# A change to a kernel

A Trainium2 kernel in Tile. Each change is traced through the code before it is run; then its result is given, and at the end why.

## The inputs

From the reference program:

~~~python
kernel_name = 'mk_adj_preln_d4_adj_64_1405c8'
~~~

The reference program's inputs, by name, type and shape:

~~~text
x: float32 [8, 2048, 64]
adj: float32 [2048, 2048]
L0_gnn_embedding: float32 [2048, 16]
L0_gnn_weight: float32 [16, 3, 64, 64]
L0_gnn_bias: float32 [16, 64]
L1_gnn_intervention_value: float32 [1, 64]
L1_gnn_W1: float32 [64, 128]
L1_gnn_b1: float32 [64]
L1_gnn_W2: float32 [64, 64]
L1_gnn_b2: float32 [64]
L2_gnn_w_nl: float32 [64, 2]
L2_gnn_b_nl: float32 [64]
L2_gnn_w_out: float32 [64, 64]
L2_gnn_b_out: float32 [64]
L3_gnn_a: float32 [128, 1]
~~~

## The kernel

This version passes the check below. Parts that the changes do not touch are left out, as marked.

~~~python
from contextlib import ExitStack, nullcontext
import concourse.bass as bass
import concourse.tile as tile
from concourse import mybir
from concourse.masks import make_identity
from concourse._compat import with_exitstack
F32 = mybir.dt.float32
F32R = mybir.dt.float32r
BF16 = mybir.dt.bfloat16
I32 = mybir.dt.int32
U8 = mybir.dt.uint8
U16 = mybir.dt.uint16
# ... lines 13 to 18 left out
INV_SQRT2 = 2.0 ** -0.5
KR, QE, CAP = 80.0, 50.0, 26.0
def kernel_body(tc: tile.TileContext, *args):
    nc = tc.nc
    with tc.tile_pool(name="flagp", bufs=1) as flagp:
        flag = flagp.tile([1, 1], I32, name="flag")
        last = uniform_path(tc, flag, *args)
# ... lines 26 to 50 left out
):
    nc = tc.nc
    P = 128
    B, N, C = x.shape
    NP = B // 2
    NCH = N // P
    NB = N // 512
    D, K = weight.shape[0], weight.shape[1]
    DG = 512 // C
    G2 = 2 * NCH
    dram = ctx.enter_context(tc.tile_pool(name="dram", bufs=1, space=bass.MemoryType.DRAM))
    pro, prx = ExitStack(), ExitStack()
    psums = [pro.enter_context(tc.tile_pool(name="psump", bufs=1, space=bass.MemoryType.PSUM))]
    consts = ctx.enter_context(tc.tile_pool(name="consts", bufs=1))
# ... lines 65 to 75 stand in the diff
        dram.tile([NB, 2, P, 512], U16, name=f"hp{layer}_{p}") for p in range(NP)
    ] for layer in range(2)]
    def bank(tag, name):
        return psums[-1].tile([P, 512], F32, tag=tag, name=name)
    def keep_warm(tag, times):
        warm = bank(tag, "warm")
        for _ in range(times):
            nc.tensor.matmul(warm[:, :P], ones, ones, start=True, stop=True)
    def block(tag, name, bufs):
        return work.tile([P, 4, 2 * C], F32, tag=tag, name=name, bufs=bufs)
# ... lines 86 to 95 left out
    def part(nb):
        return slice(4 * nb, 4 * nb + 4)
    def rows_of(a, m):
        return a.rearrange("(b p t) n -> b t p n", p=P, t=4)[m // 4, m % 4]
# ... lines 100 to 103 left out
    def nodes(acc):
        return acc.rearrange("p j f -> p (j f)").rearrange("p (e j c) -> p j e c", e=2, c=C)
    def load_x(layer, p, nb, queue=nc.sync):
        acc = block("acc", f"acc_{layer}_{p}_{nb}", 2)
        fill_x(acc, layer, p, nb, queue)
        return acc
    def fill_x(acc, layer, p, nb, queue=nc.sync):
        if layer == 0:
# ... lines 112 to 118 stand in the diff
        return t.bitcast(U16)
    def store_planes(h, layer, p, nb):
        pl = bits(block("sq", f"pl_{layer}_{p}_{nb}", 1).rearrange("p t f -> p (t f)"))
        hv = bits(h.rearrange("p t f -> p (t f)")).rearrange("p (q s) -> p s q", s=2)
        pl = pl.rearrange("p (s q) -> p s q", s=2)
        for s in range(2):
            nc.scalar.copy(pl[:, s], hv[:, s])
        nc.gpsimd.dma_start(hp[layer][p][nb].rearrange("s p q -> p s q"), pl)
    splits = []
    def split_next():
# ... lines 129 to 135 stand in the diff
                pt[:, s],
                hp[layer][p][nb, s].rearrange("p (t f) -> (p t) f", t=4),
                transpose=True,
            )
        return pt
    def join_planes(pt, out):
        ov = bits(out).rearrange("f (t n s) -> f s t n", t=4, s=2)
        for s in range(2):
            nc.scalar.copy(ov[:, s], pt[:, s].rearrange("f (n t) -> f t n", t=4))
        return out
    def load_crow(nb, name, tag="crow"):
        t = work.tile([P, 512], F32, tag=tag, name=f"crow_{name}", bufs=2)
        nc.sync.dma_start(t, crowD[:, nb * 512:(nb + 1) * 512].to_broadcast([P, 512]))
        return t
# ... lines 150 to 157 left out
    squares, lows, stored, products = [], [], [], []
    ahead = []
# ... lines 160 to 163 left out
        nc.vector.tensor_reduce(each(mean), nodes(xt), axis=AX.X, op=ALU.add)
# ... lines 165 to 178 left out
        powers.append(nc.gpsimd.tensor_tensor(rstd, var, mhalf, op=ALU.pow))
# ... lines 180 to 186 left out
    def norm_relu(xt, name, done, out_=None):
        n = norm_stages(xt, name, done, out_)
        next(n)
        pending.append([n, 2])
    def go_on():
        with tc.issue_after(ahead.pop().ins) if ahead else nullcontext():
            for e in list(pending):
                next(e[0])
                e[1] -= 1
                if e[1] == 0:
                    pending.remove(e)
        if lastp:
            split_next()
        ahead.clear()
        if later:
            later.pop(0)()
    def all_done():
        while pending:
# ... lines 205 to 212 stand in the diff
        copies.append(nc.scalar.copy(Hv, src))
        def rest():
            lows.append(nc.vector.tensor_tensor(Lv, src, Hv.bitcast(F32), op=ALU.subtract))
        rest() if later is None else later.append(rest)
        return Hq, Lq
    def scaled(ps, out, crow):
        crow, to = (a.rearrange("p (t q) -> p t q", t=4) for a in (crow, out))
# ... lines 220 to 224 left out
    def product(hl, nb, name, out, crow, fill={}, tag="mm"):
        ps = bank(tag, f"bv_{name}")
        chunks(ps, hl, nb, range(NCH), fill)
        return scaled(ps, out, crow)
    def chunks(ps, hl, nb, ms, fill={}):
# ... lines 230 to 236 stand in the diff
                fill[m]()
    def transposed(src, name):
        pt = psums[-1].tile([P, 4, P], F32, tag="tr", name=f"pt_{name}")
        for t in range(4):
            nc.tensor.transpose(pt[:, t, :], src(t), ident)
        return pt
    def to_feat(h, out, name):
        pt = transposed(lambda t: h[:, t, :], name)
        nc.scalar.copy(out, pt.rearrange("p t n -> p (t n)"))
# ... lines 246 to 255 stand in the diff
                also(z)
            stored.append(
# ... lines 258 to 269 stand in the diff
    x01, loads = [], []
    def load_x01(queue):
        p, nb = norm_order[len(x01)]
        nm = f"x_{p}_{nb}"
        if p == 1:
            t = term(1, nm).rearrange("p (j f) -> p j f", j=4)
        else:
            t = block("acc" if nb < 2 else "crow", nm, 2)
# ... lines 278 to 285 stand in the diff
            tensor=adj.tensor, offset=adj.offset + 4 * q * (P * N + P),
            ap=[[N, P], [P * N + P, 4], [1, P]],
        )))
    def make_cols(q):
        for t in range(4):
            nc.vector.scalar_tensor_tensor(
                dg[q][:, t, :], dg[q][:, t, :], 1.0, ident,
# ... lines 293 to 304 stand in the diff
            with tc.issue_after(order[-1].ins):
                f(i)
            order.append(loads[-1])
    def behind_a(f, made):
        with tc.issue_after(chain_a[-1].ins) if chain_a else nullcontext():
            f()
        chain_a.append(made[-1])
# ... lines 312 to 318 stand in the diff
    def make_crow(nb):
        pg = transposed(lambda t: cols[:, 4 * nb + t, :].to_broadcast([P, P]), f"c_{nb}")
        tag = "crow" if nb < 2 else "acc"
        crow = work.tile([P, 512], F32, tag=tag, name=f"crow_{nb}", bufs=2)
        nc.vector.tensor_copy(
            crow.rearrange("p (t q) -> p t q", t=4),
# ... lines 325 to 330 left out
    dg = [spare("HL"[q % 2], f"dg_{q}").rearrange("p (j n) -> p j n", j=4) for q in range(NB)]
# ... lines 332 to 359 left out
    def bias_products(last):
        for g in range(2):
# ... lines 362 to 365 left out
            nc.gpsimd.dma_start(
                biasD[:, 8 * g:8 * g + 8, :], bnb[g].rearrange("p (j c) -> p j c", c=C)
            )
# ... lines 369 to 391 stand in the diff
    def behind_v(f):
        with tc.issue_after(chain_v[-1].ins) if chain_v else nullcontext():
            f()
    def low():
        behind_v(rests.pop(0))
# ... lines 397 to 399 left out
        p, nb = norm_order[k]
# ... lines 401 to 419 left out
        stage(k, 2)
    def step(p, m, banks):
# ... lines 422 to 428 stand in the diff
    banks = [[bank(f"b{4 * p + nb}", f"bv_{p}_{nb}a") for nb in range(4 - p)] for p in range(2)]
    keep_warm("tr", 34)
    for _ in range(2):
# ... lines 432 to 436 left out
    with tc.issue_after(order[-1].ins):
        order.append(make_mask())
    for i in range(2):
# ... lines 440 to 450 stand in the diff
    low()
    stage(1, 2)
    plan = {
        1: ((row, 5), (xb, 4), (row, 6)), 2: ((xb, 5), (row, 7), (load_emb, 0)),
# ... lines 455 to 461 stand in the diff
    for m in range(NCH):
        if m == 12:
# ... lines 464 to 484 left out
        last = step(0, m, banks[0])
        if m > 0:
            with tc.issue_after(last.ins):
                last = step(1, m - 1, banks[1])
        if m > 13:
            with tc.issue_after(last.ins):
                for nb in (0, 1) if m == 14 else (2, 3):
# ... lines 492 to 513 stand in the diff
    for m in range(NCH):
        if m in (2, 7, 12):
# ... lines 516 to 533 stand in the diff
            t.rearrange("p (b c) -> p b c", b=2),
            bass.AP(tensor=src.tensor, offset=src.offset, ap=[[0, P], [0, 2], [1, C]]),
        )
# ... lines 537 to 548 stand in the diff
        col(b1[:, None], 1, "b1c", b1c)
        b2c = col(b2[:, None], 1, "b2c")
        bnl = col(b_nl[:, None], 1, "bnl")
        wn = col(w_nl, 2, "wnl")
        ws = consts.tile([P, 1], F32, name="wsum")
        raw = block("z", "wz0", 3)
# ... lines 555 to 563 left out
        ps = psums[-1].tile([P, 4, P], F32, tag="tr", name="wP")
        b2b, bnb = b2c.to_broadcast([P, P]), bnl.to_broadcast([P, P])
        pairs = ((raw[:, 2], tr[:, 0]), (raw[:, 2], tr[:, 1]), (b2b, tr[:, 1]), (bnb, tr[:, 3]))
        for i, (lhsT, rhs) in enumerate(pairs):
            nc.tensor.matmul(ps[:, i, :], lhsT, rhs, start=True, stop=True)
        nc.vector.tensor_copy(pr, ps)
        p1 = bank("tr", "wb1s")
        nc.tensor.matmul(p1[:, :1], tr[:, 0], b2c, start=True, stop=True)
# ... lines 572 to 580 stand in the diff
        nc.gpsimd.dma_start(wD[:, 4:8], pr)
        yield
    w1e = consts.tile([P, P], F32, name="w1e")
    ivt = consts.tile([P, 1], F32, name="ivt")
# ... lines 585 to 587 left out
        return lastp[0].tile([P, 512], F32, tag="fm", name=name, bufs=4)
    two = (slice(0, C), slice(C, P))
    mapped = []
    def back_two(fTs, wmat, name):
        ps = psums[-1].tile([P, 2, 512], F32, tag="big", name=f"bn_{name}")
# ... lines 593 to 604 left out
        ps = bank("mm", f"bn_{name}").rearrange("p (t f) -> p t f", t=4)
# ... lines 606 to 611 left out
    def begin_next(n, q):
        if n >= len(items):
            return
        layer, p = items[n]
        nm = f"{layer}_{p}_{q}"
        hl, gT = ops.setdefault(n, ([], []))
# ... lines 618 to 624 stand in the diff
            nc.scalar.copy(gT[0][:, 0:1], ivt)
    def first_operand(q):
        hl, gT = ops[0]
        hl.append(halves(back_whole(gT[q], w1e, f"u_{q}"), f"u_{q}"))
# ... lines 629 to 634 left out
    def rows4(r, times=4):
        return r.rearrange("p (b c) -> p b c", b=2)[:, None].to_broadcast([P, times, 2, C])
    def store_h(z, p, nb):
        nc.gpsimd.dma_start(hs[p][:, part(nb), :], z)
    def keep(p, nb, acc, name, more, store=store_h):
# ... lines 640 to 784 stand in the diff
        if len(tested) == NCH * NB:
            return
        i, q = divmod(len(tested), NB)
        rows, part_ = slice(i * P, (i + 1) * P), slice(q * 512, (q + 1) * 512)
        st = lastp[0].tile([P, 512], F32, name="st", bufs=3)
        nc.sync.dma_start(st, adj[rows, part_])
        mt = lastp[0].tile([P, 512], BF16, name="mt", bufs=3)
        nc.sync.dma_start(mt, MD[part_, rows], transpose=True)
# ... lines 793 to 795 left out
        st, mt = tested[k]
# ... lines 797 to 813 left out
    def step1(n, p, st, hl, gT):
        last = st == 2
        nm = f"1_{p}_{st}"
# ... lines 817 to 861 left out
        other = n > 0 and st == 0
        fill = {}
# ... lines 864 to 874 left out
        chunks(ps0, hl, 0, halves_of[1])
        scale(ps0, 0)
        add(0)
        go_on()
        chunks(ps1, hl, 1, halves_of[1])
# ... lines 880 to 885 stand in the diff
            fill = {5: lambda: begin_next(n + 1, 0), 11: lambda: begin_next(n + 1, 1)}
        chunks(ps2, hl, 2, range(NCH), fill)
# ... lines 888 to 892 left out
        fill = {}
        if last and n + 1 < NP:
            fill = {6: lambda: begin_next(n + 1, 2), 9: lambda: halve_two(n + 1, 0)}
        elif last:
            fill = {
                4: lambda: (begin_next(n + 1, 0), begin_next(n + 1, 1)),
                12: lambda: begin_next(n + 1, 2),
            }
        ps3 = sums_of(3)
        chunks(ps3, hl, 3, range(NCH), fill)
# ... lines 903 to 908 stand in the diff
        carry.append(put_off)
        return hl_new, g_new
    def layer1(n, p):
        hl, gT = ops[n]
        for st in range(3):
            hl, gT = step1(n, p, st, hl, gT)
# ... lines 915 to 921 left out
    def finish2(g, count=1):
# ... lines 923 to 938 left out
        p, nb = divmod(g, NB)
# ... lines 940 to 971 left out
        for nb in range(NB):
# ... lines 973 to 983 left out
        hl, _ = ops[n]
# ... lines 985 to 995 left out
        for nb in range(NB):
# ... lines 997 to 1014 left out
            e = lastp[0].tile([P, 512], F32, tag="st", name=f"e_{nm}", bufs=3)
# ... lines 1016 to 1023 left out
    for _ in range(3):
        test_load()
    for n, (layer, p) in enumerate(items):
# ... lines 1027 to 1050 left out
):
    nc = tc.nc
    P = 128
    B, N, C = x.shape
    NP = B // 2
    NCH = N // P
    NB = N // 512
    D, K = weight.shape[0], weight.shape[1]
    DG = 512 // C
    G2 = 2 * NCH
    consts = ctx.enter_context(tc.tile_pool(name="g_consts", bufs=1))
    adjp = ctx.enter_context(tc.tile_pool(name="g_adjp", bufs=1))
    work = ctx.enter_context(tc.tile_pool(name="g_work", bufs=2))
    small = ctx.enter_context(tc.tile_pool(name="g_small", bufs=2))
    dram = ctx.enter_context(tc.tile_pool(name="g_dram", bufs=1, space=bass.MemoryType.DRAM))
    psum = ctx.enter_context(tc.tile_pool(name="g_psum", bufs=2, space=bass.MemoryType.PSUM))
    adjT = adjp.tile([P, NB, NCH, 512], F32, name="adjT")
    xs = [dram.tile([P, NCH, 2 * C], F32, name=f"g_xs{p}") for p in range(NP)]
    def node_tile(name):
        return work.tile([P, NCH, 2 * C], F32, tag="nm", name=name)
    def feat_tile(name):
        return work.tile([P, N], F32, tag="fm", name=name)
    def blk(tag, name, parts=P):
        return work.tile([parts, 512], F32, tag=tag, name=name)
    def bank(tag, name):
        return psum.tile([P, 512], F32, tag=tag, name=name)
# ... lines 1077 to 1082 left out
    def load_x(layer, p):
        xt = work.tile([P, NCH, 2 * C], F32, tag="x", name=f"x_{layer}_{p}")
        if layer == 0:
            for bb in range(2):
                nc.sync.dma_start(
                    xt[:, :, bb * C:(bb + 1) * C], x[2 * p + bb].rearrange("(j p) c -> p j c", p=P)
                )
        else:
            nc.sync.dma_start(xt, xs[p])
        return xt
# ... lines 1093 to 1104 left out
    def norm_relu(xt, name, pad=0):
        if pad:
            h = work.tile([P, NCH, 2, C + pad], F32, tag="nm", name=f"h_{name}")
            hg = h.rearrange("p j b c -> p (j b) c")[:, :, :C]
        else:
            h = node_tile(f"h_{name}")
            hg = groups(h)
        mean = small.tile([P, G2], F32, name="mean")
        nc.vector.tensor_reduce(mean, groups(xt), axis=AX.X, op=ALU.add)
        nc.vector.tensor_scalar(mean, mean, 1.0 / C, None, op0=ALU.mult)
        nc.vector.tensor_tensor(hg, groups(xt), spread(mean, C), op=ALU.subtract)
        var = small.tile([P, G2], F32, name="var")
        for q in range(4):
            sq = blk("blkb", f"sq_{name}_{q}")
            nc.scalar.activation(sq.rearrange("p (g c) -> p g c", c=C), hg[:, 8 * q:8 * q + 8, :], AF.Square)
            nc.vector.tensor_reduce(
                var[:, 8 * q:8 * q + 8], sq.rearrange("p (g c) -> p g c", c=C), axis=AX.X, op=ALU.add
            )
        nc.vector.tensor_scalar(var, var, 1.0 / C, EPS, op0=ALU.mult, op1=ALU.add)
        rstd = small.tile([P, G2], F32, name="rstd")
        nc.gpsimd.tensor_tensor(rstd, var, mhalf, op=ALU.pow)
        nc.vector.scalar_tensor_tensor(
            hg, hg, 0.0, spread(rstd, C), op0=ALU.max, op1=ALU.mult
        )
        return h
    def adj_mm(v, nb, name):
        ps = bank("mm", f"av_{name}_{nb}")
# ... lines 1132 to 1134 left out
    def to_feat(v, name):
        vT = feat_tile(f"T_{name}")
        for nb in range(NB):
            ps = bank("tr", f"tf_{name}_{nb}")
            for t in range(4):
                nc.tensor.transpose(ps[:, t * P:(t + 1) * P], v[:, 4 * nb + t, :], ident)
            nc.scalar.copy(vT[:, nb * 512:(nb + 1) * 512], ps)
        return vT
    x_next = load_x(0, 0)
    l0 = ExitStack()
    l0p = l0.enter_context(tc.tile_pool(name="g_l0p", bufs=1))
    emb = l0p.tile([P, NCH, D], F32, name="emb")
# ... lines 1147 to 1165 left out
    wt = l0p.tile([P, K, D * C], F32, name="wt")
    for k in range(K):
        for hf in range(2):
# ... lines 1169 to 1189 left out
    def two_halves(src, width, name, pool=None):
        t = (pool or consts).tile([P, width], F32, name=name)
        for hf in range(2):
            nc.sync.dma_start(t[hf * C:(hf + 1) * C, :], src)
        return t
    def row(src, reps, name, pool=None):
        t = (pool or consts).tile([P, reps, C], F32, name=name)
        nc.sync.dma_start(t, bass.AP(tensor=src.tensor, offset=src.offset, ap=[[0, P], [0, reps], [1, C]]))
        return t
    def block_diag_T(src, name, pool=None):
        st = blk("blka", f"st_{name}", C)
        for hf in range(2):
            nc.sync.dma_start(st[:, hf * C:(hf + 1) * C], src)
        ps = bank("tr", f"ps_{name}")
# ... lines 1204 to 1206 left out
        for hf in range(2):
# ... lines 1208 to 1218 left out
        for hf in range(2):
# ... lines 1220 to 1226 left out
        ps = bank("tr", "ps_r1e")
# ... lines 1228 to 1233 left out
        ps = bank("tr", "ps_b1s")
# ... lines 1235 to 1239 left out
        for hf in range(2):
# ... lines 1241 to 1248 left out
        wn = two_halves(w_nl, 2, "wnl", pool)
        ws = pool.tile([P, 1], F32, name="wsum")
        nc.vector.tensor_scalar(wn, wn, INV_SQRT2, None, op0=ALU.mult)
# ... lines 1252 to 1254 left out
        nm = f"0_{p}"
        t1T = feat_tile(f"t1T_{p}")
        t1 = node_tile(f"t1_{p}")
        for nb in range(NB):
# ... lines 1259 to 1270 left out
        t0T = to_feat(h, nm)
# ... lines 1272 to 1277 left out
        for nb in range(NB):
# ... lines 1279 to 1288 left out
                    y = psum.tile([P, 2, 512], F32, tag="big", name=f"y_{p}_{j}_{dg}")
# ... lines 1290 to 1304 left out
        ps = psum.tile([P, 4, 2 * C], F32, tag="big", name=f"bn_{name}")
# ... lines 1306 to 1314 left out
        steps = 3
# ... lines 1316 to 1318 left out
        for nb in range(NB):
# ... lines 1320 to 1354 left out
        for nb in range(NB):
# ... lines 1356 to 1364 left out
        for nb in range(NB):
# ... lines 1366 to 1396 left out
        E = l3p.tile([P, NCH, 2], F32, name="E")
# ... lines 1398 to 1401 left out
        nc.scalar.activation(E, s2, AF.Exp, bias=qe_col)
# ... lines 1403 to 1408 left out
        nc.vector.tensor_tensor(hg, hg, spread(Ef, C), op=ALU.mult)
# ... lines 1410 to 1413 left out
        for bb in range(2):
# ... lines 1415 to 1425 left out
                acc = psum.tile([P, 2, 512], F32, tag="big", name=f"acc_{p}_{bb}_{n2}")
# ... lines 1427 to 1450 left out
            po = psum.tile([P, 4, P], F32, tag="mm", name=f"po_{nm}")
# ... lines 1452 to 1478 left out
    nxt = {}
    nxt["x"] = x_next
    nxt["h"] = norm_relu(x_next, "0_0")
    for n in range(4 * NP):
        layer, p = n // NP, n % NP
# ... lines 1484 to 1486 left out
        if layer == 3 and p == 0:
            l3p = l3.enter_context(tc.tile_pool(name="g_l3p", bufs=2))
# ... lines 1489 to 1518 left out
def kernel(**inputs):
# ... lines 1520 to 1526 left out
    for name in _INS:
        a = _np.ascontiguousarray(inputs[name])
        arrays[f"in_{name}_dram"] = a
        args.append(nc.dram_tensor(f"in_{name}_dram", a.shape, _mybir.dt.from_np(a.dtype), kind="ExternalInput").ap())
    for i, (shape, dtype) in enumerate(_OUTS):
        dt = _mybir.dt.from_np(_np.dtype(dtype))
        args.append(nc.dram_tensor(f"out_{i}_dram", shape, dt, kind="ExternalOutput").ap())
# ... lines 1534 to 1538 left out
~~~

## The check

Each version is built for the chip and then run in the instruction-level simulator with its race detector on. The run must end, and the outputs must be finite and agree with the reference within bounds. A version can fail by a data race, a semaphore race, a deadlock, NaN or inf, wrong values, a read of memory that it has not written, or a refusal by the build. The simulator fills memory that was never written with NaN and refuses most reads of bytes that still belong to an earlier tile. Tile gives a tile its slot at its first write; tiles of one tag take their slots in the order in which the code first writes them, while other ready work may be reordered; a deadlock over slots is found when the kernel is built. The race detector takes semaphore waits and drains, with what follows from them, as order. Queue order serves between TensorE's matmuls and transposes, except in the row-tile case below; on another engine it does not order a compute instruction's write after an earlier compute instruction's read, whatever the distance. It also counts as data races, when nothing orders them, two engines on one PSUM bank and 32-partition quadrant, reads included; two matmuls from different row tiles of one tiling mode into one bank and quadrant; and two Pool instructions in which different Q7 cores both read or both write the same 16 partitions, the cores being counted from each operand's start partition. A wait on an engine's compute instruction covers its earlier compute instructions. Most reads of SBUF or PSUM bytes last written under another tensor's name are refused, padding included.

## Change 1, to the kernel above

~~~diff
--- before.py
+++ after.py
@@ -65,11 +65,22 @@
     adjp = ctx.enter_context(tc.tile_pool(name="adjp", bufs=1))
     small = ctx.enter_context(tc.tile_pool(name="small", bufs=2))
     work = ctx.enter_context(tc.tile_pool(name="work", bufs=2))
-    BT = adjp.tile([P, NCH, N], F32R, name="BT")
+    rights, mids = [ExitStack()], []
+    sums_ = rights[0].enter_context(tc.tile_pool(name="adjh", bufs=1, side="right"))
+    BTs = [
+        (sums_ if g else adjp).tile([P, 4, N], F32R, name=f"BT_{g}") for g in range(NCH // 4)
+    ]
+    def bt(m):
+        return BTs[m // 4][:, m % 4]
+    def btf(m):
+        return BTs[m // 4].bitcast(F32)[:, m % 4]
     xs = [dram.tile([P, NCH, 2 * C], F32, name=f"xs{p}") for p in range(NP)]
     hs = [dram.tile([P, NCH, 2 * C], F32, name=f"hs{p}") for p in range(NP)]
     crowD = dram.tile([1, N], F32, name="crowD")
     biasD = dram.tile([P, NCH, C], F32, name="biasD")
+    TD = [dram.tile([K, C, 4, 2, B, C], F32, name=f"TD{nb}") for nb in range(NB)]
+    yD = [dram.tile([4, 2 * B, C, C], F32, name=f"yD{nb}") for nb in range(NB)]
+    embD = dram.tile([P, N], F32, name="embD")
     t1D = dram.tile([P, N], F32, name="t1D")
     MD = dram.tile([N, N], BF16, name="MD")
     hp = [[
@@ -112,7 +123,7 @@
             return queue.dma_start(runs(acc), runs_of(x, p, nb))
         return queue.dma_start(acc, xs[p][:, part(nb), :])
     def load_h(p, nb, name, pool):
-        t = pool.tile([P, 4, 2 * C], F32, tag="hb", name=f"hb_{name}", bufs=2 if lastp else 3)
+        t = pool.tile([P, 4, 2 * C], F32, tag="hb", name=f"hb_{name}", bufs=hbufs[-1])
         (nc.sync if lastp else nc.scalar).dma_start(t, hs[p][:, part(nb), :])
         return t
     def bits(t):
@@ -129,7 +140,7 @@
         if splits:
             splits.pop(0)()
     def load_planes(layer, p, nb, pool):
-        t = pool.tile([P, 512], F32, tag="hb", name=f"pt_{layer}_{p}_{nb}", bufs=2 if lastp else 3)
+        t = pool.tile([P, 512], F32, tag="hb", name=f"pt_{layer}_{p}_{nb}", bufs=hbufs[-1])
         pt = bits(t).rearrange("f (s n) -> f s n", s=2)
         for s in range(2):
             nc.sync.dma_start(
@@ -205,8 +216,9 @@
             go_on()
     copies = []
     lastp = []
+    hbufs = [3]
     def halves(src, name, pool=None, later=None):
-        pool, bufs = (work, 6) if pool is None else (pool, 4)
+        pool, bufs = (mids[-1], 6) if pool is None else (pool, 4)
         Hq = pool.tile([P, 4, 2 * C], F32R, tag="H", name=f"H_{name}", bufs=bufs)
         Lq = pool.tile([P, 4, 2 * C], F32R, tag="L", name=f"L_{name}", bufs=bufs)
         Hv, Lv = (split(a) if len(src.shape) == 4 else a for a in (Hq, Lq))
@@ -230,7 +242,7 @@
         for m in ms:
             for i in range(2):
                 nc.tensor.matmul(
-                    ps, hl[m // 4][i][:, m % 4, :], BT[:, m, nb * 512:(nb + 1) * 512],
+                    ps, hl[m // 4][i][:, m % 4, :], bt(m)[:, nb * 512:(nb + 1) * 512],
                     start=(m == 0 and i == 0), stop=(m == NCH - 1 and i == 1),
                 )
             if m in fill:
@@ -246,10 +258,16 @@
         return out
     l0 = ExitStack()
     l0t = ctx.enter_context(tc.tile_pool(name="l0t", bufs=1))
-    l0f = []
     def term(k, name):
-        pool = l0t if k == 1 else l0f[0]
-        return pool.tile([P, 512], F32, tag=f"t{k}", name=name, bufs=(2, 4, 1)[k])
+        if k == 1:
+            return l0t.tile([P, 512], F32, tag="t1", name=name, bufs=4)
+        return l0q.tile([P, 512], F32, tag="tf", name=name, bufs=3)
+    def store_t(k, p, nb, t):
+        for e in range(2):
+            nc.sync.dma_start(
+                TD[nb][k, :, :, :, 2 * p + e, :].rearrange("i t h q -> i (t h) q"),
+                t[e * C:(e + 1) * C, :].rearrange("i (f q) -> i f q", q=C),
+            )
     def norm_0(p, nb, also=None, xt=None):
         def done(z):
             if also is not None:
@@ -258,12 +276,24 @@
                 (nc.gpsimd if xt is None else nc.scalar).dma_start(hs[p][:, part(nb), :], z)
             )
             if xt is None:
-                splits.append(lambda: store_planes(z, 0, p, nb))
+                splits.append(lambda: planed(z, p, nb))
         if xt is not None:
             return norm_stages(xt, f"0_{p}_{nb}", done, None)
-        norm_relu(load_x(0, p, nb), f"0_{p}_{nb}", done)
+        acc = load_x(0, p, nb)
+        norm_relu(acc, f"0_{p}_{nb}", done)
+        add_bias(acc, p, nb)
+    def add_bias(acc, p, nb):
+        bn = l0q.tile([P, 4, C], F32, name="bn", bufs=2)
+        nc.sync.dma_start(bn, biasD[:, part(nb), :])
+        nc.gpsimd.tensor_tensor(
+            nodes(acc), nodes(acc), bn[:, :, None, :].to_broadcast([P, 4, 2, C]), op=ALU.add
+        )
+        kept.append(nc.gpsimd.dma_start(xs[p][:, part(nb), :], acc))
     l0p = l0.enter_context(tc.tile_pool(name="l0p", bufs=1))
-    wt = l0p.tile([P, K, D * C], F32, name="wt")
+    wg = l0p.tile([P, D, K * C], F32, name="wg")
+    hlp = ExitStack()
+    mids.append(hlp.enter_context(tc.tile_pool(name="hlp", bufs=1)))
+    chain, kept = [], []
     prox = prx.enter_context(tc.tile_pool(name="prox", bufs=1))
     emb = consts.tile([P, NCH, D], F32, name="emb")
     norm_order = tuple((p, nb) for nb in range(NB) for p in range(2))
@@ -278,8 +308,7 @@
         loads.append(fill_x(t, 0, p, nb, queue))
         x01.append(t)
     def spare(tag, name):
-        return work.tile([P, 512], F32, tag=tag, name=name, bufs=6)
-    BTf = BT.bitcast(F32)
+        return mids[-1].tile([P, 512], F32, tag=tag, name=name, bufs=6)
     cols = consts.tile([P, NCH, 1], F32, name="cols")
     def load_dg(q):
         loads.append(nc.gpsimd.dma_start(dg[q], bass.AP(
@@ -293,12 +322,7 @@
                 op0=ALU.mult, op1=ALU.mult, accum_out=cols[:, 4 * q + t, :],
             )
     def load_adj(m):
-        loads.append(nc.gpsimd.dma_start(BT[:, m, :], rows_of(adj, m)))
-    def load_wt(k):
-        loads.append(nc.gpsimd.dma_start(
-            wt[:C, k, :].rearrange("i (d o) -> i d o", d=D),
-            weight[:, k].rearrange("d i o -> i d o"),
-        ))
+        loads.append(nc.gpsimd.dma_start(bt(m), rows_of(adj, m)))
     def pool_loads(behind, what):
         order.append(behind)
         for f, i in what:
@@ -312,7 +336,7 @@
     def sign(m):
         def half(hf):
             part_ = slice(hf * (N // 2), (hf + 1) * (N // 2))
-            signs.append(nc.scalar.activation(BT[:, m, part_], BTf[:, m, part_], AF.Sign))
+            signs.append(nc.scalar.activation(bt(m)[:, part_], btf(m)[:, part_], AF.Sign))
         for hf in range(2):
             behind_a(lambda: half(hf), signs)
     crows = []
@@ -369,23 +393,6 @@
     def back(src, p, nb):
         pt = transposed(lambda t: src[:, t * P:(t + 1) * P], f"t1_{p}_{nb}")
         return halves(pt, f"t1_{p}_{nb}")
-    def term1(p, hl, behind):
-        t1T, hl1 = [], []
-        def go_back(nb):
-            hl1.append(back(t1T[nb], p, nb))
-        for nb in range(NB):
-            nm = f"0_{p}_{nb}a"
-            t1T.append(product(
-                hl, nb, nm, term(1, f"t1T_{nm}"), load_crow(nb, nm),
-                fill={8: lambda: go_back(2)} if nb == 3 else {},
-            ))
-            if nb in (1, 2):
-                go_back(nb - 1)
-            go_on()
-            split_next()
-            behind(nb)
-        go_back(3)
-        return t1T, hl1
     hls = ([], [])
     rests = []
     chain_v, chain_a, signs = [], [], []
@@ -422,7 +429,7 @@
         for i in range(2):
             for nb, ps in enumerate(banks):
                 last = nc.tensor.matmul(
-                    ps, hls[p][m // 4][i][:, m % 4, :], BT[:, m, nb * 512:(nb + 1) * 512],
+                    ps, hls[p][m // 4][i][:, m % 4, :], bt(m)[:, nb * 512:(nb + 1) * 512],
                     start=(m == 0 and i == 0), stop=(m == NCH - 1 and i == 1),
                 )
         return last
@@ -440,11 +447,11 @@
         stage(0, i)
         stage(1, i)
     behind_a(lambda: signs.append(nc.scalar.activation(
-        BT[:, 0, :N // 2], BTf[:, 0, :N // 2], AF.Sign
+        bt(0)[:, :N // 2], btf(0)[:, :N // 2], AF.Sign
     )), signs)
     stage(0, 2)
     behind_v(lambda: signs.append(nc.vector.tensor_scalar(
-        BT[:, 0, N // 2:], BTf[:, 0, N // 2:], 0.0, None, op0=ALU.is_gt
+        bt(0)[:, N // 2:], btf(0)[:, N // 2:], 0.0, None, op0=ALU.is_gt
     )))
     chain_v.append(signs[-1])
     sign(1)
@@ -455,7 +462,7 @@
         3: ((row, 8), (row, 9)), 4: ((xb, 6), (row, 10), (row, 11), (load_bias, 0)),
         5: ((xb, 7), (row, 12), (row, 13)),
         6: ((row, 14), (dia, 0), (dia, 1), (row, 15), (dia, 2), (dia, 3)),
-        7: tuple((load_wt, i) for i in range(K)),
+        7: (),
     }
     with tc.issue_after(order[-1].ins):
         pool_loads(powers[1], plan[1])
@@ -492,22 +499,20 @@
                     make_crow(nb)
     with tc.issue_after(last.ins):
         step(1, NCH - 1, banks[1])
-    for k in range(K):
-        wt_load = nc.sync.dma_start(wt[C:, k, :], wt[:C, k, :])
     t1T, hl1 = [], []
     for nb in range(NB):
         t1T.append(scaled(banks[0][nb], term(1, f"t1T_0_0_{nb}"), crows[nb]))
+        store_t(1, 0, nb, t1T[nb])
     def to_t1D(ps, nb):
         tx = work.tile([P, 512], F32, tag="z", name=f"t1T_0_1_{nb}a", bufs=3)
         scaled(ps, tx, crows[nb])
         nc.gpsimd.dma_start(t1D[:, nb * 512:(nb + 1) * 512], tx)
+        store_t(1, 1, nb, tx)
     def go_back(nb):
         hl1.append(back(t1T[nb], 0, nb))
     go_back(0)
     for nb in range(3):
         to_t1D(banks[1][nb], nb)
-    h_first = spare("H", "h_first").rearrange("p (j f) -> p j f", j=4)
-    nc.sync.dma_start(h_first, hs[0][:, part(0), :])
     nm = "0_1_3a"
     tx = work.tile([P, 512], F32, tag="z", name=f"t1T_{nm}", bufs=3)
     ps = bank("b1", f"bv_{nm}")
@@ -516,18 +521,21 @@
             go_back(1 + m // 5)
         for i in range(2):
             nc.tensor.matmul(
-                ps, hls[1][m // 4][i][:, m % 4, :], BT[:, m, 3 * 512:],
+                ps, hls[1][m // 4][i][:, m % 4, :], bt(m)[:, 3 * 512:],
                 start=(m == 0 and i == 0), stop=(m == NCH - 1 and i == 1),
             )
     scaled(ps, tx, crows[3])
     nc.gpsimd.dma_start(t1D[:, 3 * 512:], tx)
-    with tc.issue_after(lows[-1].ins):
-        nc.vector.tensor_tensor(wt[:, 0, :], wt[:, 0, :], wt[:, 2, :], op=ALU.subtract)
-        nc.vector.tensor_scalar(wt[:, 2, :], wt[:, 2, :], 2.0, None, op0=ALU.mult)
+    store_t(1, 1, 3, tx)
     ahead.clear()
     prx.close()
-    l0f.append(l0.enter_context(tc.tile_pool(name="l0f", bufs=1)))
-    l0q = l0.enter_context(tc.tile_pool(name="l0q", bufs=1))
+    pro.close()
+    tip = ExitStack()
+    psums.append(tip.enter_context(tc.tile_pool(
+        name="psumt", bufs=2, space=bass.MemoryType.PSUM, reuse_waits="tile"
+    )))
+    l0s = ExitStack()
+    l0q = l0s.enter_context(tc.tile_pool(name="l0q", bufs=1))
     wD = dram.tile([P, 8, P], F32, name="wD")
     def fill_row(t, src):
         nc.sync.dma_start(
@@ -537,12 +545,10 @@
     def col(src, width, name, t=None):
         t = consts.tile([P, width], F32, name=name) if t is None else t
         for hf in range(2):
-            with tc.issue_after(wt_load.ins):
-                nc.sync.dma_start(t[hf * C:(hf + 1) * C, :], src)
+            nc.sync.dma_start(t[hf * C:(hf + 1) * C, :], src)
         return t
-    b2r = l0q.tile([P, C], F32, name="b2r")
-    with tc.issue_after(wt_load.ins):
-        nc.sync.dma_start(b2r, b2[None, :].to_broadcast([P, C]))
+    b2r = consts.tile([P, C], F32, name="b2r")
+    nc.sync.dma_start(b2r, b2[None, :].to_broadcast([P, C]))
     b1c = consts.tile([P, 1], F32, name="b1c")
     b1s = consts.tile([P, 1], F32, name="b1s")
     def make_weights():
@@ -572,9 +578,8 @@
         nc.vector.tensor_tensor(b1s, p1[:, :1], b1c, op=ALU.add)
         fill_row(raw[:, 0, :], b_out)
         nc.vector.tensor_tensor(pr[:, 3, :], pr[:, 3, :], raw[:, 0, :], op=ALU.add)
-        with tc.issue_after(chain[-1].ins):
-            nc.vector.tensor_scalar(wn, wn, INV_SQRT2, None, op0=ALU.mult)
-            nc.vector.tensor_tensor(ws, wn[:, 0:1], wn[:, 1:2], op=ALU.add)
+        nc.vector.tensor_scalar(wn, wn, INV_SQRT2, None, op0=ALU.mult)
+        nc.vector.tensor_tensor(ws, wn[:, 0:1], wn[:, 1:2], op=ALU.add)
         nc.vector.tensor_scalar(tr[:, 3, :], tr[:, 3, :], ws, None, op0=ALU.mult)
         col(iv.rearrange("o c -> c o"), 1, "ivt", ivt)
         nc.gpsimd.dma_start(wD[:, 0:4], tr)
@@ -618,7 +623,7 @@
         if layer == 2:
             hl.append(halves(load_h(p, q, nm, lastp[0]), nm))
             return
-        pt = load_planes(1, p, q, lastp[0] if n else l0q)
+        pt = load_planes(1, p, q, lastp[0] if lastp else typ)
         with tc.issue_after(relus[-1].ins) if relus else nullcontext():
             gT.append(join_planes(pt, feat(0, f"gT_{nm}")))
         if q == 0:
@@ -640,145 +645,284 @@
         norm_relu(acc, name, lambda z: store(z, p, nb))
         nc.gpsimd.tensor_tensor(nodes(acc), nodes(acc), more, op=ALU.add)
         kept.append(nc.gpsimd.dma_start(xs[p][:, part(nb), :], acc))
-    chain, kept = [], []
-    def node_weights(p, nb, terms, between):
-        acc = load_x(0, p, nb)
-        bn = l0q.tile([P, 4, C], F32, name="bn", bufs=2)
-        nc.sync.dma_start(bn, biasD[:, part(nb), :])
-        odd = l0q.tile([P, 4, 2 * C], F32, name="odd")
-        av, ov = nodes(acc), nodes(odd)
-        for t in range(4):
-            ts = slice(t * P, (t + 1) * P)
-            for dg in range(D // DG):
-                y = psums[-1].tile([P, 2, 512], F32, tag="big", name=f"y_{p}_{nb}_{t}_{dg}")
-                for k in range(K):
-                    for bb in range(2):
-                        hs_ = slice(bb * C, (bb + 1) * C)
-                        nc.tensor.matmul(
-                            y[:, bb, :], terms[k][hs_, ts], wt[hs_, k, dg * 512:(dg + 1) * 512],
-                            start=(k == 0), stop=(k == K - 1),
+    ready, t0s = [], []
+    def planed(z, p, nb):
+        store_planes(z, 0, p, nb)
+        ready.append((p, nb))
+    def restage(p, q):
+        h = block("z", f"h_{p}_{q}", 3)
+        nc.sync.dma_start(h, hs[p][:, part(q), :])
+        splits.append(lambda: planed(h, p, q))
+    def fetch_t0():
+        if ready:
+            p, nb = ready.pop(0)
+            t0s.append((load_planes(0, p, nb, l0q), p, nb))
+    def turn_t0():
+        if t0s:
+            pt, p, nb = t0s.pop(0)
+            store_t(0, p, nb, join_planes(pt, term(0, f"t0T_{p}_{nb}")))
+    def make_emb(nb):
+        e4 = term(0, f"e4_{nb}").rearrange("p (t r d) -> p t r d", t=4, r=4)
+        nc.gpsimd.memset(e4, 0.0)
+        for r in range(4):
+            nc.gpsimd.tensor_copy(e4[:, :, r, :D], emb[:, part(nb), :])
+        et = term(0, f"et_{nb}")
+        pt = transposed(lambda t: e4[:, t].rearrange("p r d -> p (r d)"), f"e_{nb}")
+        nc.scalar.copy(et, pt.rearrange("p t n -> p (t n)"))
+        nc.sync.dma_start(embD[:, nb * 512:(nb + 1) * 512], et)
+    def make_wg(hf):
+        ih = slice(hf * (C // 2), (hf + 1) * (C // 2))
+        raw = []
+        for k in range(K):
+            t = term(0, f"wr_{hf}_{k}")
+            nc.gpsimd.memset(t, 0.0)
+            for r in range(4):
+                nc.sync.dma_start(
+                    t[32 * r:32 * r + D, :].rearrange("d (i o) -> d i o", o=D),
+                    weight[:, k, ih, D * r:D * r + D],
+                )
+            raw.append(t.rearrange("d (i o) -> d o i", o=D))
+        def to(k):
+            return wg[:, :, k * C + hf * (C // 2):k * C + (hf + 1) * (C // 2)]
+        nc.vector.tensor_tensor(to(0), raw[0], raw[2], op=ALU.subtract)
+        nc.vector.tensor_copy(to(1), raw[1])
+        nc.vector.tensor_scalar(to(2), raw[2], 2.0, None, op0=ALU.mult)
+    def source(kind, p, q):
+        if kind == "b":
+            t = l0q.tile([P, 512], F32, tag="hb", name=f"t1b_{q}", bufs=hbufs[-1])
+            nc.scalar.dma_start(t, t1D[:, q * 512:(q + 1) * 512])
+            return lambda: back(t, p, q)
+        h = load_h(p, q, f"0_{p}_{q}", l0q)
+        return lambda: halves(h, f"0_{p}_{q}")
+    steps = make_weights()
+    rounds = [("b", 0), ("b", 1), ("a", 2), ("b", 2), ("a", 3), ("b", 3)]
+    hl = hl1
+    for n, (kind, p) in enumerate(rounds):
+        after = rounds[n + 1] if n + 1 < len(rounds) else None
+        own = kind == "a"
+        nxt, srcs, t1T = [], {}, []
+        for nb in range(NB):
+            i = 4 * n + nb
+            nm = f"0_{p}_{nb}{kind}"
+            split_next()
+            if i < 8:
+                norm_0(2 + i // 4, nb)
+            elif i < 16:
+                restage(i // 4 - 2, nb)
+                acc = load_x(0, i // 4 - 2, nb)
+                add_bias(acc, i // 4 - 2, nb)
+            elif i < 20:
+                make_emb(nb)
+            elif i < 22:
+                make_wg(i - 20)
+            if i in (18, 20):
+                next(steps)
+            fetch_t0()
+            crow = load_crow(nb, nm)
+            if after and not own and nb < 3:
+                srcs[nb] = source(*after, nb)
+            fill = {4: turn_t0}
+            def make(q, src):
+                return lambda: nxt.append(src[q]())
+            def turn(q, tiles, p):
+                return lambda: nxt.append(back(tiles[q], p, q))
+            if own and nb > 0:
+                fill[8] = turn(nb - 1, t1T, p)
+            elif after and not own:
+                if nb in (1, 2):
+                    fill[8] = make(nb - 1, srcs)
+                elif nb == 3:
+                    srcs[3] = source(*after, 3)
+                    fill[6] = make(2, srcs)
+                    fill[10] = make(3, srcs)
+            if kind == "b" and nb == 0 and n and rounds[n - 1][0] == "a":
+                fill[2] = late
+            t = product(hl, nb, nm, term(1 if own else 2, f"t{2 - own}T_{nm}"), crow, fill=fill)
+            store_t(1 if own else 2, p, nb, t)
+            if own:
+                t1T.append(t)
+            go_on()
+            go_on()
+            if i < NCH:
+                nc.gpsimd.dma_start(rows_of(MD, i), btf(i))
+        if own:
+            def late(nxt=nxt, t1T=t1T, p=p):
+                nxt.append(back(t1T[3], p, 3))
+        if after:
+            hl = nxt
+    while splits or ready or t0s:
+        split_next()
+        fetch_t0()
+        turn_t0()
+    l0s.close()
+    hlp.close()
+    mids.pop()
+    rights.pop().close()
+    tip.close()
+    psums.pop()
+    wps = ExitStack()
+    wp = wps.enter_context(tc.tile_pool(name="wp", bufs=1, side="right", reuse_waits="tile"))
+    typs = ExitStack()
+    typ = typs.enter_context(tc.tile_pool(name="typ", bufs=1, reuse_waits="tile"))
+    pys = ExitStack()
+    psy = pys.enter_context(tc.tile_pool(
+        name="psumy", bufs=2, space=bass.MemoryType.PSUM, reuse_waits="tile"
+    ))
+    hbufs.append(2)
+    tts = [typ.tile([P, 2, 2 * B, C], F32, name=f"tt_{i}") for i in range(2)]
+    t2s = [typ.tile([P, 2 * B, C], F32, name=f"t2_{i}") for i in range(2)]
+    for tt, t2 in zip(tts, t2s):
+        for hf in range(2):
+            other = slice(B * (1 - hf), B * (2 - hf))
+            nc.gpsimd.memset(tt[:, hf, other, :], 0.0)
+            nc.gpsimd.memset(t2[hf * C:(hf + 1) * C, other, :], 0.0)
+    es_, ws_ = {}, {}
+    def load_group(g):
+        nb, t = divmod(g, 4)
+        own = [slice(B * hf, B * hf + B) for hf in range(2)]
+        es_[g] = typ.tile([P, P], F32, tag="E", name=f"E_{g}", bufs=2)
+        nc.sync.dma_start(es_[g], embD[:, g * P:(g + 1) * P])
+        rows = TD[nb].rearrange("k i t h b q -> (k i) t h b q")
+        for hf in range(2):
+            nc.sync.dma_start(tts[g % 2][:, hf, own[hf], :], rows[:P, t, hf])
+        for hf in range(2):
+            nc.sync.dma_start(
+                t2s[g % 2][hf * C:(hf + 1) * C, own[hf], :], rows[P:, t, hf]
+            )
+    steps_y = []
+    def in_turn():
+        return tc.issue_after(steps_y[-1].ins) if steps_y else nullcontext()
+    def make_w(g, i):
+        if i == 0:
+            ws_[g] = (
+                wp.tile([P, P, C], F32, tag="w1", name=f"w1_{g}", bufs=2),
+                wp.tile([P, C, C], F32, tag="w2", name=f"w2_{g}", bufs=2),
+            )
+        e = es_[g]
+        ps = [psy.tile([P, 2, 512], F32, tag="gen", name=f"gen_{g}_{i}_{h}", bufs=3) for h in range(2)]
+        with in_turn():
+            if i < 4:
+                w = ws_[g][0]
+                per = 4
+                for o in range(4):
+                    for r in range(4):
+                        rs = slice(32 * r, 32 * r + D)
+                        last = nc.tensor.matmul(
+                            ps[r // 2][:, r % 2, o * P:(o + 1) * P],
+                            wg[rs, 4 * i + o, :P], e[rs, :], start=True, stop=True,
                         )
-                for d in range(DG):
-                    e = dg * DG + d
-                    yd, ec = y[:, :, d * C:(d + 1) * C], emb[:, 4 * nb + t, e:e + 1]
-                    xj = (av, ov)[d % 2][:, t]
-                    old = xj if e != 1 else bn[:, t, None, :].to_broadcast([P, 2, C])
-                    last = nc.vector.scalar_tensor_tensor(
-                        xj, yd, ec, old, op0=ALU.mult, op1=ALU.add
+                at = 4 * i
+            else:
+                w = ws_[g][1]
+                per = 8
+                for o in range(8):
+                    for c in range(2):
+                        for r in range(4):
+                            rs = slice(32 * r, 32 * r + D)
+                            last = nc.tensor.matmul(
+                                ps[r // 2][two[c], r % 2, o * C:(o + 1) * C],
+                                wg[rs, 8 * (i - 4) + o, P:], e[rs, two[c]], start=True, stop=True,
+                            )
+                at = 8 * (i - 4)
+        steps_y.append(last)
+        for h in range(2):
+            to = w.rearrange("p n (r o) -> p r n o", r=4)[:, 2 * h:2 * h + 2, :, at:at + per]
+            src = ps[h].rearrange("p r (o n) -> p r n o", o=per)
+            if h == 0:
+                nc.vector.tensor_copy(to, src)
+            else:
+                nc.scalar.copy(to, src)
+    yps = {}
+    def apply_w(g, u):
+        bk, s_ = divmod(u, 8)
+        if s_ == 0:
+            yps[g, bk] = psy.tile([P, 512], F32, tag="yb", name=f"yb_{g}_{bk}")
+        w1_, w2_ = ws_[g]
+        tt, t2 = tts[g % 2], t2s[g % 2]
+        with in_turn():
+            for m in range(3):
+                for j in range(4):
+                    x_ = 32 * bk + 8 * j + s_
+                    lhsT = (tt.rearrange("p h b q -> p (h b) q")[:, :, x_], tt[:, 1, :, x_], t2[:, :, x_])[m]
+                    wide = 32 if m == 0 else 2 * B
+                    rhs = (w1_[:, x_, :], w1_[:, C + x_, :], w2_[:, x_, :])[m]
+                    last = nc.tensor.matmul(
+                        yps[g, bk][32 * j:32 * j + wide, s_ * C:(s_ + 1) * C], lhsT, rhs,
+                        start=(m == 0), stop=(m == 2),
                     )
-            ahead.append(last)
-            chain.append(last)
-            go_on()
-            between(nb, t)
-        nc.vector.tensor_tensor(acc, acc, odd, op=ALU.add)
+        steps_y.append(last)
+        if s_ == 7:
+            nb, t = divmod(g, 4)
+            ys = typ.tile([P, 512], F32, tag="ys", name=f"ys_{g}_{bk}", bufs=2)
+            if bk == 0:
+                nc.scalar.copy(ys, yps[g, bk])
+            else:
+                nc.vector.tensor_copy(ys, yps[g, bk])
+            for j in range(4):
+                at = 32 * bk + 8 * j
+                nc.sync.dma_start(
+                    yD[nb][t, :, at:at + 8, :].rearrange("b q o -> b (q o)"),
+                    ys[32 * j:32 * j + 2 * B, :],
+                )
+    def x1_block(p, nb):
+        acc = load_x(1, p, nb)
+        yt = block("z", f"yt_{p}_{nb}", 3)
+        yv = yt.rearrange("p j f -> p (j f)").rearrange("p (e t c) -> p e t c", e=2, t=4)
+        for hf in range(2):
+            for e in range(2):
+                nc.sync.dma_start(
+                    yv[hf * C:(hf + 1) * C, e],
+                    yD[nb][:, B * hf + 2 * p + e, :, :].rearrange("t q c -> q t c"),
+                )
+        nc.vector.tensor_tensor(acc, acc, yt, op=ALU.add)
         keep(p, nb, acc, f"1_{p}_{nb}", b2r[:, None, None].to_broadcast([P, 4, 2, C]),
              lambda z, p, nb: splits.append(lambda: store_planes(z, 1, p, nb)))
-    first_t0, restaged = [], []
-    def restage():
-        p, q = divmod(len(restaged) + 1, NB)
-        if p < 2:
-            h = block("z", f"h_{p}_{q}", 3)
-            restaged.append(nc.sync.dma_start(h, hs[p][:, part(q), :]))
-            splits.append(lambda: store_planes(h, 0, p, q))
-    for p in range(NP):
-        hl_next, t1T_next = [], []
-        loaded = {}
-        def load_next(q):
-            nm = f"0_{p + 1}_{q}"
-            if p == 0:
-                loaded[q] = l0q.tile([P, 512], F32, tag="hb", name=f"t1b_{nm}", bufs=3)
-                nc.scalar.dma_start(loaded[q], t1D[:, q * 512:(q + 1) * 512])
-            elif p + 1 < NP:
-                loaded[q] = load_h(p + 1, q, nm, l0q)
-        def halve_next(q):
-            if q in loaded:
-                src = loaded.pop(q)
-                with tc.issue_after(chain[-1].ins):
-                    hl_next.append(
-                        back(src, 1, q) if p == 0 else halves(src, f"0_{p + 1}_{q}")
-                    )
-        def between(nb, t):
-            if t == 2 and ahead_t0:
-                join_planes(*ahead_t0)
-            with tc.issue_after(chain[-1].ins), tc.issue_after(copies[-1].ins):
+    load_group(0)
+    for i in range(6):
+        make_w(0, i)
+    for g in range(NCH):
+        if g + 1 < NCH:
+            load_group(g + 1)
+        u = 0
+        for i, count in enumerate((3, 3, 2, 3, 3, 2)):
+            if g + 1 < NCH:
+                make_w(g + 1, i)
+            for _ in range(count):
+                apply_w(g, u)
+                u += 1
+            if i % 2:
                 split_next()
-            if t == 0 and 4 * p + nb + 1 < 4 * NP:
-                at = divmod(4 * p + nb + 1, NB)
-                ahead_t0.extend((load_planes(0, *at, l0q), term(0, "t0T_%d_%d" % at)))
-            if t == 1 and p == 0:
-                restage()
-            if p + 1 == NP and t == 3 and nb > 1:
-                begin_next(0, 3 * (nb - 2))
-            if 4 * p + nb + 1 == 4 * NP:
-                if t == 0:
-                    begin_next(0, 2)
-                if t < 3:
-                    first_operand(t)
-            elif nb == 2 and t == 1:
-                halve_next(0)
-            elif nb == 3:
-                halve_next(t + 1)
-                if t == 0:
-                    load_next(3)
-        def reload_t1(q):
-            t = term(1, f"t1T_0_1_{q}")
-            nc.sync.dma_start(t, t1D[:, q * 512:(q + 1) * 512])
-            t1T_next.append(t)
-        if p > 1:
-            steps = make_weights()
-            def behind(nb):
-                if p + 1 < NP:
-                    norm_0(p + 1, nb)
-                elif nb in (0, 2):
-                    next(steps)
-            t1T, hl1 = term1(p, hl, behind)
-        for nb in range(NB):
-            nm = f"0_{p}_{nb}b"
-            crow = load_crow(nb, nm)
-            t2T = product(
-                hl1, nb, nm, term(2, f"t2T_{nm}"), crow,
-                fill={5: lambda: first_t0.append(
-                    to_feat(h_first, term(0, "t0T_0_0"), "0_0_0")
-                )} if p + nb == 0 else {},
-                tag="mm" if p + nb else "b6",
-            )
-            if p + nb == 0:
-                t0T = first_t0[0]
-            go_on()
-            ahead_t0 = []
-            if p + nb == 0:
-                pro.close()
-                psums.append(ctx.enter_context(
-                    tc.tile_pool(name="psum", bufs=2, space=bass.MemoryType.PSUM)
-                ))
-            if p == 0:
-                restage()
-            if nb == 3:
-                load_next(2)
-            if 4 * p + nb + 1 == 4 * NP:
-                begin_next(0, 1)
-            node_weights(p, nb, (t0T, t1T[nb], t2T), between)
-            t0T = ahead_t0[-1] if ahead_t0 else None
-            if nb in (1, 2):
-                load_next(nb - 1)
-            with tc.issue_after(kept[-1].ins):
-                m = 4 * p + nb
-                nc.gpsimd.dma_start(rows_of(MD, m), BTf[:, m, :])
-            if p == 0:
-                reload_t1(nb)
-                norm_0(2, nb)
-        if p == 0:
-            hl1, t1T = hl_next, t1T_next
-        else:
-            hl = hl_next
-    while splits:
-        split_next()
+                go_on()
+        if g % 4 == 3:
+            x1_block(0, g // 4)
+        if g % 4 == 2 and g > 4:
+            begin_next(0, g // 4 - 1)
+    typs.close()
+    hbufs[-1] = 2
+    wps.close()
     l0.close()
+    pys.close()
+    rights.append(ExitStack())
+    hi2 = rights[0].enter_context(tc.tile_pool(name="adjr", bufs=1, side="right", reuse_waits="tile"))
+    BTs[1:] = [hi2.tile([P, 4, N], F32R, name=f"BTr_{g}") for g in range(1, NCH // 4)]
+    for m in range(4, NCH):
+        nc.gpsimd.dma_start(bt(m), rows_of(MD, m))
+    ctx.enter_context(rights[0])
+    psums.append(ctx.enter_context(tc.tile_pool(
+        name="psum", bufs=2, space=bass.MemoryType.PSUM, reuse_waits="tile"
+    )))
+    mids.append(ctx.enter_context(tc.tile_pool(name="hlq", bufs=1, reuse_waits="tile")))
     lastw = ctx.enter_context(tc.tile_pool(name="lastw", bufs=1))
     wl = lastw.tile([P, 8, P], F32, name="wl")
     nc.sync.dma_start(wl, wD)
     w1vT, w1eT, w2T, wos, w1v2, w1e2, r1e, rbo = (wl[:, i, :] for i in range(8))
     lastp.append(ctx.enter_context(tc.tile_pool(name="lastp", bufs=1)))
+    all_done()
+    while splits:
+        split_next()
+    for q in range(3):
+        first_operand(q)
+    begin_next(0, 3)
     bad = lastp[0].tile([P, NCH, NB], F32, name="bad")
     tested = []
     def test_load():
@@ -880,6 +1024,8 @@
         scale(ps1, 1)
         add(1)
         go_on()
+        if st < 2 and n + 1 < NP:
+            x1_block(p + 1, 2 * st)
         ps2 = sums_of(2)
         fill = {}
         if last and n + 1 < NP:
@@ -903,6 +1049,8 @@
         scale(ps3, 3)
         add(3)
         go_on()
+        if st < 2 and n + 1 < NP:
+            x1_block(p + 1, 2 * st + 1)
         def put_off():
             ps = maps_two(2)
             return lambda: finish_two(2, ps)
~~~

### Trace

1. The hunks, in order.
- `BT` splits into `BT_0` (adjp) and `BT_1..3` (pool `adjh`, right side), read through `bt`/`btf`. DRAM tiles `TD`, `yD`, `embD` are added.
- `hb` takes its bufs from `hbufs[-1]`. `halves` and `spare` use `mids[-1]` (`hlp`, H and L, 6 each).
- `term` keeps t1 (4) and adds `tf` (3). `store_t` writes `TD`; `add_bias` writes `xs`.
- `wt` becomes `wg` [128,16,192]. `term1`, `load_wt` and `h_first` go.
- `pro` closes early and `psumt` opens. `col`, `b2r` and `make_weights` lose their `issue_after` wrappers.
- `node_weights` and the p loop become six rounds, then a phase with `typ`, `wp`, `psumy`, `load_group`, `make_w`, `apply_w` and `x1_block`.
- `BTs[1:]` reload from `MD`. `x1_block` calls enter `step1`.

2. Sizes. `wr` has free length 512 with `o=D` against C/2 rows, and `D*r` for r to 3 must cover C. So D=16 and C=64. The m=0 width 32 equals 4B, so B=8, NP=4, NB=4, NCH=16.

3. Are the pools nested and large enough? The left stack is `l0p`, `hlp`, `prox`, then `l0q`; the closes run prx, l0s, hlp, and later typs, then l0. `wp` holds w1 2×32 KiB and w2 2×16 KiB, 96 KiB, exactly what the three closed `BT` quarters held. `typ` is 16+8+1+4+4 = 33 KiB, against 24 for `hlp` plus 14 for `l0q` before it. There is no growth there.

4. PSUM banks. `psumy` has gen 3×2 banks and yb 2×1, eight in all. `psumt` is opened after `pro.close()` with tags tr and mm, four banks. During the y phase `psums[-1]` is the closed `psump`; the printed lines of `begin_next`, `x1_block` and `keep` request no bank there. `psum` is appended before `first_operand`.

5. Do row tiles meet in a bank in `make_w`? `rs = slice(32*r, 32*r+D)` gives row tiles 0, 32, 64 and 96. Output is `ps[r // 2][:, r % 2, ...]`: r=0 takes ps0 bank 0, r=1 ps0 bank 1, r=2 ps1 bank 0, r=3 ps1 bank 1. Each row tile has its own bank. A reused gen slot waits for the Vector or Scalar copy, which waited for the old matmuls. For i=4 and 5, outputs go to `two[c]` with eight 64-column pieces, filling 512. Every one has start=True and nothing accumulates.

6. Accumulation in `apply_w`. For u=0: m=0 writes 32 rows at 32j with start, m=1 and m=2 add 16 rows into the same columns. The Trainium skill's PSUM page says a start clears bits over the bank for the quadrants written; the previous s_ group in quadrant j has finished by then, and the other quadrants are independent. u=15 gives bk=1, s_=7, x_=39+8j, at most 63. Counts 3+3+2+3+3+2=16. All 128 rows of yb are written by the m=0 matmuls before `ys` reads them.

7. Values. `wg[:, :, :P]` holds (k0-k2) and k1, and `TD` rows `(k i)` below 128 are k=0,1. `P:` holds 2·k2, matching `t2s`. Zeros in `other` cancel the wrong half; m=1 adds the second half with `w1_[:, C + x_]`. Output index r·16+o matches `weight[..., D*r:D*r+D]`. `yD` [t, b, q, o] is read at B·hf+2p+e into `(e t c)`, the layout of `nodes`. This is consistent.

8. H/L slots (6). In a b round at nb=3 there are four hl and nxt 0,1. `fill[6]` takes hl[0]'s slot, last read at m=3; `fill[10]` takes hl[1]'s, last read at m=7. In an own round `fill[8]` fits the same way, and `late` runs at m=2 of the next round, before `hl[3]` is needed at m=12. No cycle appears.

9. hb slots (3). At nb=0: pt0, s0. At nb=1: pt1, s1 in the slot of pt0. At nb=3: s2, pt3, s3. Each reuse relies on an earlier release. `tf` needs three raw tiles together in `make_wg`; the earlier ones end in `store_t` or `embD` DMAs, in the transposes of `make_emb` or in the Vector instructions of an earlier `make_wg`, all already written. This holds.

10. Are DRAM reads preceded by writes? `hs[2]` part 3 is made at i=3 (two `go_on`) and loaded at i=7. All 16 MD rows are stored for i<16, before `rights.pop().close()`. `TD` k=0 receives 16 blocks from `ready`, with a drain loop after the rounds. `begin_next(0, 0)` at g=6 follows `x1_block(0, 0)` at g=3; the go_on and split calls of g=4 write its planes. For p+1, block 3 is started after the last `go_on` of st=1; two `go_on` calls at st=2 finish and store it.

11. `add_bias` after `norm_relu` changes `acc` in place. `keep` has the same sequence of calls; the stage bodies are left out, so which later stage reads xt is not visible.

12. Reload: `bt(m)` from bf16 `MD` is a cast issued from gpsimd, the issuer that the Trainium skill's DMA page requires for casts. The values are 0 or 1, exact in bf16.

13. New Pool instructions. In the rounds, `memset(e4)`, `memset(t)` and the tensor_copies all start at partition 0. In the y phase:
`nc.gpsimd.memset(tt[:, hf, other, :], 0.0)` and
`nc.gpsimd.memset(t2[hf * C:(hf + 1) * C, other, :], 0.0)`.
At hf=1 the second starts at partition 64. Counting cores from the operand's start, core 0 writes partitions 64–79, core 1 80–95, core 2 96–111, core 3 112–127. The `tt` memset just before starts at 0, so there core 4 writes 64–79, through core 7 on 112–127. Different cores write the same 16 partitions in adjacent Pool instructions.

14. Is anything ordering the two? They write different tiles, with no read between, so no data dependency asks for a wait. The slot waits are on the previous users of the memory, not on the neighbouring memset. The Trainium skill's GPSIMD page says consecutive Pool instructions are no barrier between Q7 cores. The next trip repeats it: `t2_0[64:]` is followed by the `tt_1` memset over all partitions. The bytes are disjoint, but the check's rule names partitions and includes reads against reads, so disjoint bytes do not close it.

15. Weighing. Slots, banks, space, indices and DRAM order close on printed lines. What stays open is the pair of Pool memsets at start partitions 0 and 64, with no wait visible. The forecast is a data race there, reduced by the chance that the builder orders such pairs or that the detector wants common bytes.

Verdict before the run: it fails with a data race (chance of passing: 46 in 100).

### Result

The version passed the check.

## Why change 1 passed

A near version read memory that it had not written, or went out of bounds:

~~~text
RuntimeError: Attempt to read data for psum tensor yb_0_0_2766 (id: 78) accessed memory that's potentially conflicting with
  - bv_1_2a_152 (line 90, id: 7)
~~~

From that version to this one:

~~~diff
--- before.py
+++ after.py
@@ -844,8 +844,9 @@
                 for j in range(4):
                     x_ = 32 * bk + 8 * j + s_
-                    lhsT = (tt[:, 0, :, x_], tt[:, 1, :, x_], t2[:, :, x_])[m]
+                    lhsT = (tt.rearrange("p h b q -> p (h b) q")[:, :, x_], tt[:, 1, :, x_], t2[:, :, x_])[m]
+                    wide = 32 if m == 0 else 2 * B
                     rhs = (w1_[:, x_, :], w1_[:, C + x_, :], w2_[:, x_, :])[m]
                     last = nc.tensor.matmul(
-                        yps[g, bk][32 * j:32 * j + 2 * B, s_ * C:(s_ + 1) * C], lhsT, rhs,
+                        yps[g, bk][32 * j:32 * j + wide, s_ * C:(s_ + 1) * C], lhsT, rhs,
                         start=(m == 0), stop=(m == 2),
                     )
~~~

The fragile place is the copy of `yps[g, bk]` into `ys`, which reads all 128 partitions of a PSUM bank. Only `2 * B` = 16 rows of each 32-row group are wanted, and the later DMAs take only `ys[32 * j:32 * j + 2 * B, :]`.

In the near version each matmul wrote just those 16 rows. The copy then read rows 16 to 31 of each group, 64 partitions in all, which still belonged to an old bank. The message names `yb_0_0_2766` against `bv_1_2a_152`, a tile of the closed prologue pool.

Here the m=0 `lhsT` is `tt.rearrange("p h b q -> p (h b) q")[:, :, x_]`, 4B = 32 columns, and `wide = 32 if m == 0 else 2 * B` widens its output. Four values of j and eight of `s_`, at 64 columns each, cover 128 × 512 before the copy at `s_ == 7`. The extra rows hold finite values that no store takes. The wanted 16 rows still get the `tt[:, 0]` product first, then m=1 and m=2 on top.

The deciding rule, that most reads of bytes last written under another tensor's name are refused, comes from the check and the message. The PSUM skill page supports the accumulation: `start` clears bits only in the bank and quadrants written, and each quadrant's three matmuls are issued in order.

On a chip. No chip run of this version is shown, and a pass in the simulator leaves that open.

The trace in hindsight. Steps 14 and 15 carried the forecast wrong. They took `nc.gpsimd.memset(tt[:, hf, other, :], 0.0)` beside `nc.gpsimd.memset(t2[hf * C:(hf + 1) * C, other, :], 0.0)` as a race because different cores serve partitions 64 to 127. The core map of step 13 is right, and the check's rule does name partitions; what was assumed is that no wait orders the pair, because none is visible in the printed lines. `tts` and `t2s` are separate tiles of `typ`, and neither memset reads anything, so no byte is touched by both. That alone does not clear the pair, since the check's wording asks only for the same 16 partitions; the GPSIMD skill page describes stale bytes that a different core wrote. The passing version still has this pair. The run did not report it, and neither the run nor the printed lines show why.

Step 6 found the place that mattered: "All 128 rows of yb are written by the m=0 matmuls before `ys` reads them". Step 15 gave it no weight. Step 12's claim that the reloaded values are 0 or 1 rests on the sign of the `adj` data, which is not printed.

To carry over. When small matmuls are packed into 32-row groups of a bank and evacuated by one full-height copy, count the rows each group writes against the rows the copy reads. Two Pool instructions with different start partitions that both read or both write the same 16 partitions need an order between them; a wait that is not visible in the source is a reason for doubt, not proof of a race.
